# A change to a kernel

A Trainium2 kernel in raw Bass. Each change is traced through the code before it is run; then its result is given, and at the end why.

## The inputs

From the reference program:

~~~python
kernel_name = 'mk_xattn_ffn_d1_seqx_r8_a7a450'
~~~

The reference program's inputs, by name, type and shape:

~~~text
x: float32 [16, 128, 256]
ctx_1024: float32 [16, 128, 128]
L0_xattn_Wq: float32 [256, 2048]
L0_xattn_Wk: float32 [128, 2048]
L0_xattn_Wv: float32 [128, 2048]
L0_xattn_Wo: float32 [2048, 256]
L0_xattn_gq: float32 [128]
L0_xattn_gk: float32 [128]
L0_ffn_w_gate: float32 [1024, 256]
L0_ffn_w_up: float32 [1024, 256]
L0_ffn_w_down: float32 [256, 1024]
L0_ffn_ln_weight: float32 [1024]
~~~

## The kernel

This version passes the check below. Parts that the changes do not touch are left out, as marked.

~~~python
from contextlib import ExitStack
import concourse.bass as bass
from concourse import mybir
from concourse.alu_op_type import AluOpType as ALU
F32 = mybir.dt.float32
# ... lines 6 to 13 stand in the diff
H, D = 16, 128
INNER = H * D
FF = 1024
KT = DM // P
G, HG = 4, 4
GW = HG * D
NT = B * G
FJ = FF // P
# ... lines 22 to 25 left out
TINY = 1e-15
ROUND = 12582912.0
TOP = 4096.0
# ... lines 29 to 32 left out
P_SCALE = 32768.0
O_SHIFT = 2.0 ** -12
AT_SSQ, AT_TK, AT_S, AT_TP, AT_O, AT_E = 1, 2, 3, 4, 5, 6
# ... lines 36 to 38 left out
FW = 3 * KT * FF // F_CHUNKS
# ... lines 40 to 48 stand in the diff
    with stack:
        def sb(name, shape, dt=F32):
            return stack.enter_context(nc.sbuf_tensor(name, shape, dt))
        def pb(name, shape, dt=F32):
            return stack.enter_context(nc.psum_tensor(name, shape, dt))
        def sem(name):
            return stack.enter_context(nc.semaphore(name))
        xs = sb("xs", [P, B, DM])
        hT = sb("hT", [P, 2, KT, B * SQ], F16)
        wqs = sb("wqs", [P, 2, KT, INNER], F16)
        wks = sb("wks", [P, 2, INNER], F16)
        cTs = sb("cTs", [P, 2, B * SKV], F16)
        cs = sb("cs", [P, 2, B, CD], F16)
        As = sb("As", [P, 2, H, DM], F16)
        stage = sb("stage", [P, 6144])
        wq_f = stage[:, 0:KT * INNER].rearrange("p (k n) -> p k n", k=KT)
        wk_f = stage[:, KT * INNER:6144]
# ... lines 66 to 90 stand in the diff
        epsq = sb("epsq", [P, 1])
        epsk = sb("epsk", [P, 1])
# ... lines 93 to 121 stand in the diff
        KB, QB = KQ[:, 0:GW], KQ[:, GW:2 * GW]
        SB, OB = SO[:, 0:GW], SO[:, GW:2 * GW]
        TK = pb("TK", [P, 2 * GW], F16)
# ... lines 125 to 133 stand in the diff
        wvo_in = sem("wvo_in")
        g_in = sem("g_in")
        ffn_in = sem("ffn_in")
        consts = sem("consts")
        chain = sem("chain")
        pchain = sem("pchain")
# ... lines 140 to 160 stand in the diff
        k_ps = sem("k_ps")
# ... lines 162 to 175 left out
        qse_ok = sem("qse_ok")
        rq_ok = sem("rq_ok")
# ... lines 178 to 189 left out
        olo_ok = sem("olo_ok")
# ... lines 191 to 197 stand in the diff
        tern = raw[:, 0:3072].bitcast(F16)
        wgq = tern[:, 0:2048].rearrange("p (k n) -> p k n", k=KT)
        wuq = tern[:, 2048:4096].rearrange("p (k n) -> p k n", k=KT)
# ... lines 201 to 210 left out
                                           "hin", "hfa", "hcd"))
# ... lines 212 to 220 stand in the diff
        hjunk = slots(stage[:, 5 * FF:6 * FF].bitcast(F16), 2)
        wsum_ok = sem("wsum_ok")
        wgs_ok = sem("wgs_ok")
        wscl_ok = sem("wscl_ok")
# ... lines 225 to 278 left out
        def now(b, g):
            return G * b + g if isinstance(b, int) else -1
# ... lines 281 to 299 left out
        def group_cols(g):
            return slice(g * GW, (g + 1) * GW)
        splits = [(lambda i: cTs[:, i, 0:512], cT_f[:, 0:512], 1)]
# ... lines 303 to 327 stand in the diff
                sp.dma_start(out[t], fo[:, t % 2, :]).then_inc(stored[t % 2], 16)
            for i in range(2):
                sp.wait_ge(stored[i], 16 * B // 2)
# ... lines 331 to 360 stand in the diff
                pool.tensor_tensor(fvar[:, c], fvar[:, c], negh[:, c], ALU.pow).then_inc(f_rs, 1)
            def step(b, g):
                if live(b, g, 2):
# ... lines 364 to 366 left out
                    pool.tensor_tensor(rq[:, (g - 2) % 4, :], qse[:, s, :], negh[:, 0:HG],
                                       ALU.pow).then_inc(rq_ok, 1)
                if live(b, g, 2):
                    s = (g - 2) % 2
# ... lines 371 to 391 stand in the diff
                    need(pool, kn_ok, b, g, 0, 2)
                    pool.tensor_tensor(rk[:, s, :], kse[:, s, :], negh[:, 0:HG],
                                       ALU.pow).then_inc(rk_ok, 1)
                if live(b, g, 0):
                    s = g % 2
                    need(pool, qsq_ok, b, g, 0)
# ... lines 398 to 403 stand in the diff
                if now(b, g) == 3:
# ... lines 405 to 408 left out
                if live(b, g, 3, B):
# ... lines 410 to 412 left out
                    pool.tensor_tensor(hw[:, s, :], hh[:, s, :], lnr, ALU.mult).then_inc(f_hw, 1)
                    need(pool, f_va2, b, g, 3)
                    need(pool, f_s2, b, g, 3, 4)
                    pool.tensor_tensor(hrr[:, r, :], hva[:, r, :], negh[:, 0:1],
                                       ALU.pow).then_inc(f_rr, 1)
            steps(pool, step, ffn)
        @block.scalar
        def _(act):
# ... lines 421 to 464 stand in the diff
                    need(act, s_ps, b, g, 0, 4)
                    copy_scaled(qhl[:, g, 0, :], QB, gcol[:, 0:1])
# ... lines 467 to 469 left out
                    act.activation(qshl[:, s, 0, :], QB, ACT.Square, scale=SQ_SHIFT).then_inc(qsq_ok, 1)
                if live(b, g, 0):
                    s = g % 2
                    need(act, k_ps, b, g, 0)
# ... lines 474 to 481 stand in the diff
                    act.activation(stage[:, c], stage[:, c], ACT.Identity,
                                   scale=winv[:, bass.ds(b - 2, 1)], bias=roundc[:, 0:1]).then_inc(wr_ok, 1)
                if live(b, g, AT_O):
                    s = (g - AT_O) % 2
# ... lines 486 to 491 stand in the diff
                    need(act, kT_ps, b, g, 1, 2)
                    act.copy(khl[:, s, 0, :], kn[:, s, :]).then_inc(khi_ok, 1)
                if live(b, g, AT_S):
# ... lines 495 to 497 left out
                    for h in range(HG):
                        c = slice(h * SKV, (h + 1) * SKV)
                        ins = act.activation(pe[:, s, c], SB[:, c], ACT.Exp,
# ... lines 501 to 506 stand in the diff
                    need(act, f_hh, b, g, 3)
                    need(act, f_va2, b, g, 3, 4)
                    act.activation(hjunk[:, s, :], hh[:, s, :], ACT.Square,
                                   accum_out=hss[:, r, :]).then_inc(f_sq, 1)
                if live(b, g, AT_GU, B):
# ... lines 512 to 514 left out
                    act.activation(sil, KQ[:, :], ACT.Silu, scale=xcg[:, r, 0:1]).then_inc(f_sil, 1)
# ... lines 516 to 540 left out
        def _(dve):
            count = [0]
            def link(ins):
                count[0] += 1
                ins.then_inc(chain, 1)
                dve.wait_ge(chain, count[0])
            def statistics(i):
                c = slice(XB * i, XB * i + XB)
                dve.wait_ge(x_in[i], 16)
                for b in range(c.start, c.stop):
                    ins = dve.bn_stats(st6[:, b, :], xs[:, b, :])
                link(ins)
                for b in range(c.start, c.stop):
                    ins = dve.bn_aggr(mv[:, b, :], st6[:, b, :])
# ... lines 555 to 595 stand in the diff
            dve.tensor_scalar(epsq[:, :], scl[:, 0:1], scl[:, 0:1], Q_EPS * 2.0 ** -19, ALU.mult, ALU.mult)
# ... lines 597 to 605 stand in the diff
                    dst, src, n = splits[i]
                    dve.wait_ge(w_hi, i + 1)
# ... lines 608 to 615 stand in the diff
                    ins = dve.bn_aggr(mv[:, t, :], st6[:, t, :])
# ... lines 617 to 649 stand in the diff
                    need(dve, o_ps, b, g, 5, 2)
                    dve.tensor_copy(pT[:, s, :, :], TP[:, :].rearrange("p (a n) -> p a n", a=2)).then_inc(pT_ok, 1)
                if live(b, g, 4):
# ... lines 653 to 655 left out
                    dve.scalar_tensor_tensor(out=heads(pn[:, s, :]), in0=heads(pe[:, s, :]), scalar=P_SCALE,
                                             in1=spread(rinv[:, s, :], SKV), op0=ALU.mult,
                                             op1=ALU.mult).then_inc(pn_ok, 1)
# ... lines 659 to 663 left out
                if live(b, g, 0):
                    s = g % 2
                    need(dve, qsq_ok, b, g, 0)
                    dve.scalar_tensor_tensor(out=qhl[:, g, 1, :], in0=QB, scalar=gcol[:, 0:1],
                                             in1=qhl[:, g, 0, :], op0=ALU.mult,
                                             op1=ALU.subtract).then_inc(qlo_ok, 1)
                if live(b, g, AT_S):
                    s, r = (g - AT_S) % 2, (g - AT_S) % 4
                    need(dve, s_ps, b, g, AT_S)
                    dve.tensor_reduce(smax[:, s, :], heads(SB), axis=AX_X, op=ALU.max).then_inc(smax_ok, 1)
                if live(b, g, 0):
                    s = g % 2
                    need(dve, ksq_ok, b, g, 0)
# ... lines 677 to 682 stand in the diff
                    need(dve, rq_ok, b, g, AT_S)
                    need(dve, exp_ok, b, g, AT_S, 2)
                    dve.scalar_tensor_tensor(out=nbias[:, s, :], in0=smax[:, s, :], scalar=-1.0,
                                             in1=rq[:, r, :], op0=ALU.mult, op1=ALU.mult).then_inc(nb_ok, 1)
# ... lines 687 to 702 left out
                if live(b, g, 0):
# ... lines 704 to 706 left out
                    dve.tensor_tensor(heads(kn[:, s, :]), heads(KB), spread(rk[:, s, :], D),
                                      ALU.mult).then_inc(kn_ok, 1)
                if live(b, g, AT_SSQ):
                    s = (g - AT_SSQ) % 2
                    need(dve, ssq_ps, b, g, AT_SSQ)
# ... lines 712 to 728 stand in the diff
                                   ).then_inc(wscl_ok, 1)
                if now(b, g) == PREP_AT:
                    variances(ln_parts[0])
                if not isinstance(b, int) and g == 2:
                    c = bass.ds((b - 2) * FW, FW)
                    dve.wait_ge(wr_ok, b - 1)
                    dve.tensor_scalar(stage[:, c], stage[:, c], -ROUND, -1.0, ALU.add, ALU.max).then_inc(wcl_ok, 1)
# ... lines 736 to 739 left out
            def ffn(b, g):
# ... lines 741 to 747 left out
                if live(b, g, 4, B):
                    s, r = (g - 4) % 2, (g - 4) % SLOTS
                    need(dve, f_hw, b, g, 4)
                    dve.tensor_reduce(ham[:, r, :], hw[:, s, :], axis=AX_X, op=ALU.max,
                                      apply_absolute_value=True).then_inc(f_hm, 1)
# ... lines 753 to 772 left out
                if live(b, g, 0, B):
                    s, r = g % 2, g % SLOTS
                    need(dve, f_fx, b, g, 0)
                    dve.tensor_reduce(xam[:, r, :], fx[:, s, :], axis=AX_X, op=ALU.max,
                                      apply_absolute_value=True).then_inc(f_xm, 1)
# ... lines 778 to 811 left out
                if live(b, g, AT_DN, B):
# ... lines 813 to 816 left out
                    dve.scalar_tensor_tensor(out=fo[:, s, :], in0=EB[:, 0:DM], scalar=hcd[:, r, :],
                                             in1=xs[:, t, :], op0=ALU.mult, op1=ALU.add).then_inc(f_out, 1)
                if live(b, g, 4, B):
# ... lines 820 to 822 left out
                    dve.tensor_scalar(hq[:, s, :], hr[:, s, :], -ROUND, None, ALU.add).then_inc(f_hq, 1)
            steps(dve, step, ffn)
# ... lines 825 to 862 stand in the diff
                        c = slice((g * HG + h) * D, (g * HG + h + 1) * D)
                        for k in range(KT):
                            ins = pairs(te.matmul, QB[:, h * SQ:(h + 1) * SQ], lambda i: wqs[:, i, k, c],
                                        lambda j: hT[:, j, k, tok], k == 0, k == KT - 1)
                    ins.then_inc(q_ps, 1)
                if live(b, g, 0):
                    tok = bass.ds(b * SKV, SKV)
                    need(te, kn_ok, b, g, 0, 1)
                    pairs(te.matmul, KB, lambda i: cTs[:, i, tok],
                          lambda j: wks[:, j, g * GW:(g + 1) * GW], True, True).then_inc(k_ps, 1)
                if live(b, g, AT_S):
                    s, r = (g - AT_S) % 2, (g - AT_S) % 4
# ... lines 875 to 880 stand in the diff
                                    lambda j: kT[:, s, j, c], True, True)
                    ins.then_inc(s_ps, 1)
                if live(b, g, AT_O):
# ... lines 884 to 889 stand in the diff
                          True, True).then_inc(o_ps, 1)
                if live(b, g, AT_SSQ):
                    s = (g - AT_SSQ) % 2
                    need(te, qslo_ok, b, g, AT_SSQ)
                    need(te, qse_ok, b, g, AT_SSQ, 1)
                    for h in range(HG):
                        for a in range(2):
                            ins = te.matmul(MB[:, h:h + 1], lhsT=qshl[:, s, a, h * P:(h + 1) * P],
                                            rhs=ones[:, 0:1], start=a == 0, stop=a == 1)
# ... lines 899 to 908 stand in the diff
                    for h in range(HG):
                        ins = pairs(te.matmul, EB[:, 0:DM],
                                    lambda i: ohl[:, s, i, h * SQ:(h + 1) * SQ],
# ... lines 912 to 923 left out
                if live(b, g, AT_TP):
# ... lines 925 to 935 stand in the diff
                if now(b, g) == AT_T:
# ... lines 937 to 977 left out
_OUT = (B, SQ, DM)
def kernel(x, ctx_1024, L0_xattn_Wq, L0_xattn_Wk, L0_xattn_Wv, L0_xattn_Wo, L0_xattn_gq, L0_xattn_gk,
# ... lines 980 to 984 left out
    ctx = np.asarray(ctx_1024)
# ... lines 986 to 1001 left out
    args = [nc.dram_tensor(k, v.shape, mybir.dt.from_np(v.dtype), kind="ExternalInput").ap()
            for k, v in arrays.items()]
    args.append(nc.dram_tensor("out_0", _OUT, F32, kind="ExternalOutput").ap())
# ... lines 1005 to 1007 left out
~~~

## The check

Each version is built for the chip and then run in the instruction-level simulator with its race detector on. The run must end, and the outputs must be finite and agree with the reference within bounds. A version can fail by a data race, a semaphore race, a deadlock, NaN or inf, wrong values, a read of memory that it has not written, or a refusal by the build. The simulator fills memory that was never written with NaN and refuses most reads of bytes that still belong to an earlier tile. The race detector takes semaphore waits and drains, with what follows from them, as order. Queue order serves between TensorE's matmuls and transposes, except in the row-tile case below; on another engine it does not order a compute instruction's write after an earlier compute instruction's read, whatever the distance. It also counts as data races, when nothing orders them, two engines on one PSUM bank and 32-partition quadrant, reads included; two matmuls from different row tiles of one tiling mode into one bank and quadrant; and two Pool instructions in which different Q7 cores both read or both write the same 16 partitions, the cores being counted from each operand's start partition. A wait on an engine's compute instruction covers its earlier compute instructions. Most reads of SBUF or PSUM bytes last written under another tensor's name are refused, padding included.

## Change 1, to the kernel above

~~~diff
--- before.py
+++ after.py
@@ -6,8 +6,6 @@
 F16 = mybir.dt.float16
 ACT = mybir.ActivationFunctionType
 AX_X = mybir.AxisListType.X
-ABSMAX = bass.bass_isa.ReduceOp.absmax
-RADD = bass.bass_isa.ReduceOp.add
 P = 128
 B, SQ, DM = 16, 128, 256
 SKV, CD = 128, 128
@@ -40,9 +38,10 @@
 PREP_AT = NT
 LN_FIRST = (PREP_AT - AT_E - 1) // G
 XB = 4
-LN_SLOTS = 4
-WVO_AT = 13
-W_CHUNKS = 12
+W_CHUNKS = 6
+A_AT = {1: (0, 4), 2: (4, 8)}
+LN_AT = {-1: (0, 2), 0: (2, 4), 3: (4, 7), 4: (7, 8)}
+LN_BANK = (0, 1, 2, 3, 2, 3, 1, 3)
 SLOTS = 4
 def build_program(nc, x, ctx, ctxT, wq, wk, wvT, wo, gq, gk, wgT, wuT, wdT, lnw, out):
     stack = ExitStack()
@@ -66,25 +65,27 @@
         raw = sb("raw", [P, 4096])
         cT_f = raw[:, 0:B * SKV]
         c_f = raw[:, B * SKV:4096].rearrange("p (b n) -> p b n", b=B)
-        A_raw = sb("A_raw", [P, H * DM])
-        A_f = A_raw[:, :].rearrange("p (h n) -> p h n", h=H)
+        work = sb("work", [P, 8 * GW])
         wvo = sb("wvo", [P, 6144])
+        A_f = wvo[:, H * CD:6144].rearrange("p (h n) -> p h n", h=H)
         wvT_f = wvo[:, 0:H * CD].rearrange("p (h c) -> p h c", h=H)
         wo_f = wvo[:, H * CD:6144].rearrange("p (h n) -> p h n", h=H)
         ident = sb("ident", [P, P], F16)
         ones = sb("ones", [P, 2], F16)
+        ident_f = sb("ident_f", [P, P])
+        ones_f = sb("ones_f", [P, P])
         gqk = sb("gqk", [P, 2])
         st6 = sb("st6", [P, B, 6])
         mv = sb("mv", [P, B, 2])
         rstd = sb("rstd", [P, B])
         negh = sb("negh", [P, 16])
         amax = sb("amax", [P, 4])
-        wmax = sb("wmax", [P, W_CHUNKS])
-        gmax = sb("gmax", [P, 4])
+        wmax = sb("wmax", [P, KT])
+        gmax = sb("gmax", [P, 1])
+        gdiag = sb("gdiag", [P, 4])
         scl = sb("scl", [P, 4])
-        amaxA = sb("amaxA", [P, 4])
-        gmaxA4 = sb("gmaxA4", [P, 4])
-        gmaxA = sb("gmaxA", [P, 1])
+        amaxA = sb("amaxA", [P, 3])
+        gmaxA = sb("gmaxA", [P, 2])
         sclA = sb("sclA", [P, 1])
         gg = sb("gg", [P, 1])
         gcol = sb("gcol", [P, 1])
@@ -93,29 +94,30 @@
         mulq = sb("mulq", [P, 1])
         osc = sb("osc", [P, 1])
         tmp = sb("tmp", [P, 8])
-        kjunk = sb("kjunk", [P, 2, GW], F16)
+        kjunk = sb("kjunk", [P, GW], F16)
         kss = sb("kss", [P, 2, HG])
         kse = sb("kse", [P, 2, HG])
         rk = sb("rk", [P, 2, HG])
-        kn = wvo[:, 1 * 2 * GW:2 * 2 * GW].rearrange("p (s n) -> p s n", s=2)
+        kn = work[:, 0:2 * GW].rearrange("p (s n) -> p s n", s=2)
         khl = sb("khl", [P, 2, 2, GW], F16)
         kT = sb("kT", [P, 2, 2, GW], F16)
         qhl = sb("qhl", [P, 4, 2, GW], F16)
-        qsq = wvo[:, 2 * 2 * GW:3 * 2 * GW].rearrange("p (s n) -> p s n", s=2)
+        qsq = work[:, 2 * GW:4 * GW].rearrange("p (s n) -> p s n", s=2)
         qshl = sb("qshl", [P, 2, 2, GW], F16)
         qse = sb("qse", [P, 2, HG])
         rq = sb("rq", [P, 4, HG])
         smax = sb("smax", [P, 2, HG])
         nbias = sb("nbias", [P, 2, HG])
-        pe = wvo[:, 3 * 2 * GW:4 * 2 * GW].rearrange("p (s n) -> p s n", s=2)
+        pe = work[:, 4 * GW:6 * GW].rearrange("p (s n) -> p s n", s=2)
         psm = sb("psm", [P, 2, HG])
         rinv = sb("rinv", [P, 2, HG])
-        pn = wvo[:, 4 * 2 * GW:5 * 2 * GW].rearrange("p (s n) -> p s n", s=2)
+        pn = work[:, 6 * GW:8 * GW].rearrange("p (s n) -> p s n", s=2)
         phl = sb("phl", [P, 2, 2, GW], F16)
         pT = sb("pT", [P, 2, 2, GW], F16)
-        hf = A_raw[:, 0:LN_SLOTS * DM].rearrange("p (s n) -> p s n", s=LN_SLOTS)
-        hs = A_raw[:, LN_SLOTS * DM:2 * LN_SLOTS * DM].bitcast(F16).rearrange(
-            "p (s a n) -> p s a n", s=LN_SLOTS, a=2)
+        hf = work[:, 4 * GW:4 * GW + XB * DM].rearrange("p (s n) -> p s n", s=XB)
+        hf_late = wvo[:, 0:2 * XB * DM].rearrange("p (s n) -> p s n", s=2 * XB)
+        def hf_of(b):
+            return hf[:, b % XB, :] if b < 2 * XB else hf_late[:, b - 2 * XB, :]
         ohl = sb("ohl", [P, 2, 2, GW], F16)
         KQ = pb("KQ", [P, 2 * GW])
         SO = pb("SO", [P, 2 * GW])
@@ -125,9 +127,11 @@
         TP = pb("TP", [P, 2 * GW], F16)
         EB = pb("EB", [P, 512])
         MB = pb("MB", [P, 512])
-        A_banks = (SB, OB, EB[:, :], MB[:, :], KB, QB)
+        TKf, TPf = TK[:, :].bitcast(F32), TP[:, :].bitcast(F32)
+        A_banks = (OB, EB[:, :], TPf, SB)
+        LN_banks = (TKf, TPf, OB, EB[:, :])
         x_in = [sem(f"x_in{i}") for i in range(B // XB)]
-        wq_in = sem("wq_in")
+        wq_in = [sem(f"wq_in{i}") for i in range(KT)]
         wk_in = sem("wk_in")
         cT_in = sem("cT_in")
         c_in = sem("c_in")
@@ -140,21 +144,24 @@
         stats = sem("stats")
         rstd_ok = sem("rstd_ok")
         amax_ok = sem("amax_ok")
-        gmax_ok = sem("gmax_ok")
+        gT_ps = sem("gT_ps")
+        gdiag_ok = sem("gdiag_ok")
+        gmax_ps = sem("gmax_ps")
         scales_ok = sem("scales_ok")
         h_ok = sem("h_ok")
+        hT_ps = sem("hT_ps")
         hhi_ok = sem("hhi_ok")
         hlo_ok = sem("hlo_ok")
-        hT_ps = sem("hT_ps")
-        hT_ok = sem("hT_ok")
         w_hi = sem("w_hi")
         w_lo = sem("w_lo")
         c_hi = sem("c_hi")
         c_lo = sem("c_lo")
         A_ps = sem("A_ps")
-        A_cp = [sem(f"A_cp{i}") for i in range(2)]
+        A_cp = sem("A_cp")
         Amax_ok = sem("Amax_ok")
+        AT_ps = sem("AT_ps")
         AgM_ok = sem("AgM_ok")
+        AgM_ps = sem("AgM_ps")
         Ascl_ok = sem("Ascl_ok")
         A_hi = sem("A_hi")
         A_lo = sem("A_lo")
@@ -191,7 +198,6 @@
         e_ps = sem("e_ps")
         x1_ok = sem("x1_ok")
         absum = sb("absum", [P, 3])
-        gsum = sb("gsum", [P, 3])
         wmean = sb("wmean", [P, 3])
         winv = sb("winv", [P, F_CHUNKS])
         roundc = sb("roundc", [P, 1])
@@ -212,9 +218,9 @@
         xcg = sb("xcg", [P, SLOTS, 2])
         def slots(ap, n):
             return ap.rearrange("p (s n) -> p s n", s=n)
-        hh = slots(A_raw[:, 0:2 * FF], 2)
-        sil = A_raw[:, 2 * FF:3 * FF]
-        hqT = A_raw[:, 3 * FF:4 * FF].bitcast(F16).rearrange("p (s j n) -> p s j n", s=2, j=FJ)
+        hh = slots(work[:, 0:2 * FF], 2)
+        sil = work[:, 2 * FF:3 * FF]
+        hqT = work[:, 3 * FF:4 * FF].bitcast(F16).rearrange("p (s j n) -> p s j n", s=2, j=FJ)
         hw = slots(stage[:, 0:2 * FF], 2)
         hr = slots(stage[:, 2 * FF:4 * FF], 2)
         hq = slots(stage[:, 4 * FF:5 * FF].bitcast(F16), 2)
@@ -303,25 +309,30 @@
         for g in range(G):
             splits.append((part("k", group_cols(g)), wk_f[:, group_cols(g)], 2))
             splits.append((part("q", group_cols(g)), wq_f[:, :, group_cols(g)], 0))
-        splits.append((lambda i: cTs[:, i, 512:B * SKV], cT_f[:, 512:B * SKV], 1))
-        SPLIT_AT = {-1: (0, 3), 0: (3, 5), 1: (5, 7), 2: (7, 9), 3: (9, 10)}
-        W_SPLIT, CT_SPLIT = 9, 10
+        def c_cols(g):
+            return lambda i: cTs[:, i, group_cols(g)]
+        for g in range(1, G):
+            splits.append((c_cols(g), cT_f[:, group_cols(g)], 1))
+        SPLIT_AT = {-1: (0, 3), 0: (3, 5), 1: (5, 7), 2: (7, 9), 4: (9, 10), 5: (10, 11), 6: (11, 12)}
+        W_SPLIT, CT_SPLIT = 9, 12
         ln_parts = (slice(0, LN_FIRST), slice(LN_FIRST, B))
         @block.sync
         def _(sp):
-            for i in range(B // XB):
+            def x_load(i):
                 c = slice(XB * i, XB * i + XB)
                 sp.dma_start(xs[:, c, :], x[c].rearrange("b p n -> p b n")).then_inc(x_in[i], 16)
+            x_load(0)
             sp.dma_start(wk_f, wk).then_inc(wk_in, 16)
-            sp.dma_start(wvT_f, wvT.rearrange("(h d) c -> d h c", d=D)).then_inc(wvo_in, 16)
+            sp.dma_start(wq_f[:, 1, :], wq[P:2 * P]).then_inc(wq_in[1], 16)
+            for i in range(1, B // XB):
+                x_load(i)
             sp.dma_start(wo_f, wo.rearrange("(h d) n -> d h n", d=D)).then_inc(wvo_in, 16)
-            sp.dma_start(c_f, ctx.rearrange("b p n -> p b n")).then_inc(c_in, 16)
             sp.wait_ge(w_lo, W_SPLIT)
             for c, n, w in ((0, KT, wgT), (2048, KT, wuT), (4096, FJ, wdT)):
                 sp.dma_start(stage[:, c:c + 2048].rearrange("p (k n) -> p k n", k=n),
                              w.rearrange("(k p) n -> p k n", p=P)).then_inc(ffn_in, 16)
             sp.wait_ge(w_lo, CT_SPLIT)
-            sp.wait_ge(c_lo, 1)
+            sp.wait_ge(c_lo, B // XB)
             sp.dma_start(lnr, lnw.to_broadcast([P, FF])).then_inc(lnr_in, 16)
             for t in range(B):
                 sp.wait_ge(f_out, t + 1)
@@ -331,30 +342,26 @@
         @block.gpsimd
         def _(pool):
             pool.memset(ident[:, :], 0.0).then_inc(pchain, 1)
+            pool.memset(ident_f[:, :], 0.0).then_inc(pchain, 1)
             pool.memset(negh[:, :], -0.5).then_inc(consts, 1)
             pool.memset(ones[:, :], 1.0).then_inc(consts, 1)
+            pool.memset(ones_f[:, :], 1.0).then_inc(consts, 1)
             pool.memset(roundc[:, :], ROUND).then_inc(consts, 1)
-            pool.wait_ge(pchain, 1)
-            pool.affine_select(out=ident[:, :], in_=ident[:, :], compare_op=ALU.not_equal, fill=1.0,
-                               base=0, pattern=[[-1, P]], channel_multiplier=1).then_inc(consts, 1)
-            pool.wait_ge(consts, 4)
-            def roots(i):
+            pool.wait_ge(pchain, 2)
+            for eye in (ident, ident_f):
+                pool.affine_select(out=eye[:, :], in_=eye[:, :], compare_op=ALU.not_equal, fill=1.0,
+                                   base=0, pattern=[[-1, P]], channel_multiplier=1).then_inc(consts, 1)
+            pool.wait_ge(consts, 6)
+            def roots(lo, hi):
+                pool.wait_ge(stats, hi)
+                c = slice(XB * lo, XB * hi)
+                pool.tensor_tensor(rstd[:, c], rstd[:, c], negh[:, c], ALU.pow).then_inc(rstd_ok, 1)
+            roots(0, 1)
+            roots(1, 2)
+            def c_low(i):
                 c = slice(XB * i, XB * i + XB)
-                pool.wait_ge(stats, i + 1)
-                pool.tensor_tensor(rstd[:, c], rstd[:, c], negh[:, 0:XB], ALU.pow).then_inc(rstd_ok, 1)
-            roots(0)
-            for b in range(B):
-                if b % XB == 0 and b < B - XB:
-                    roots(b // XB + 1)
-                pool.wait_ge(hhi_ok, b + 1)
-                s = b % LN_SLOTS
-                pool.tensor_tensor(hs[:, s, 1, :], hf[:, s, :], hs[:, s, 0, :], ALU.subtract).then_inc(hlo_ok, 1)
-            pool.wait_ge(amax_ok, 1)
-            pool.partition_all_reduce(gmax[:, :], amax[:, :], P, ABSMAX).then_inc(gmax_ok, 1)
-            pool.wait_ge(scales_ok, 1)
-            pool.wait_ge(c_in, 16)
-            pool.tensor_scalar(cs[:, 0, :, :], c_f, scl[:, 1:2], None, ALU.mult)
-            pool.tensor_scalar(c_f, c_f, scl[:, 1:2], None, ALU.mult).then_inc(c_hi, 1)
+                pool.wait_ge(c_hi, i + 1)
+                pool.tensor_tensor(cs[:, 1, c, :], c_f[:, c, :], cs[:, 0, c, :], ALU.subtract).then_inc(c_lo, 1)
             def ffn_roots(i):
                 c = ln_parts[i]
                 pool.wait_ge(f_va, i + 1)
@@ -371,21 +378,12 @@
                     need(pool, khi_ok, b, g, 2)
                     pool.tensor_tensor(khl[:, s, 1, :], kn[:, s, :], khl[:, s, 0, :],
                                        ALU.subtract).then_inc(klo_ok, 1)
-                if now(b, g) == 1:
-                    pool.wait_ge(c_hi, 1)
-                    pool.tensor_tensor(cs[:, 1, :, :], c_f, cs[:, 0, :, :], ALU.subtract).then_inc(c_lo, 1)
-                if now(b, g) == 2:
-                    pool.wait_ge(Amax_ok, 2)
-                    pool.partition_all_reduce(gmaxA4[:, :], amaxA[:, :], P, ABSMAX).then_inc(AgM_ok, 1)
                 if live(b, g, 4):
                     s = (g - 4) % 2
                     need(pool, phi_ok, b, g, 4)
                     need(pool, pT_ps, b, g, 4, 2)
                     pool.tensor_tensor(phl[:, s, 1, :], pn[:, s, :], phl[:, s, 0, :],
                                        ALU.subtract).then_inc(plo_ok, 1)
-                if now(b, g) == 7:
-                    pool.wait_ge(wsum_ok, 3)
-                    pool.partition_all_reduce(gsum[:, :], absum[:, :], P, RADD).then_inc(wgs_ok, 1)
                 if live(b, g, 0):
                     s = g % 2
                     need(pool, kse_ok, b, g, 0)
@@ -398,6 +396,10 @@
                     need(pool, ssq_ps, b, g, 0, 2)
                     pool.tensor_tensor(qshl[:, s, 1, :], qsq[:, s, :], qshl[:, s, 0, :],
                                        ALU.subtract).then_inc(qslo_ok, 1)
+                if now(b, g) in range(1, 1 + B // XB):
+                    c_low(g - 1 if b == 0 else 3)
+                if now(b, g) == 2:
+                    roots(2, B // XB)
                 if now(b, g) == PREP_AT:
                     ffn_roots(0)
             def ffn(b, g):
@@ -421,44 +423,33 @@
             act.dma_start(cT_f, ctxT).then_inc(cT_in, 16)
             act.dma_start(gqk[:, 0:1], gq).then_inc(g_in, 16)
             act.dma_start(gqk[:, 1:2], gk).then_inc(g_in, 16)
-            act.dma_start(wq_f, wq.rearrange("(k p) n -> p k n", p=P)).then_inc(wq_in, 16)
+            act.dma_start(wq_f[:, 0, :], wq[0:P]).then_inc(wq_in[0], 16)
+            act.dma_start(wvT_f, wvT.rearrange("(h d) c -> d h c", d=D)).then_inc(wvo_in, 16)
+            act.dma_start(c_f, ctx.rearrange("b p n -> p b n")).then_inc(c_in, 16)
             def copy_scaled(o, i, s):
                 return act.activation(o, i, ACT.Copy, scale=s)
-            def h_high(b):
-                act.wait_ge(h_ok, b + 1)
-                if b >= LN_SLOTS:
-                    act.wait_ge(hT_ps, b - LN_SLOTS + 1)
-                act.copy(hs[:, b % LN_SLOTS, 0, :], hf[:, b % LN_SLOTS, :]).then_inc(hhi_ok, 1)
-            def h_out(b):
-                act.wait_ge(hT_ps, b + 1)
-                bank = (TK, TP)[b % 2]
-                act.copy(hT[:, :, :, b * SQ:(b + 1) * SQ],
-                         bank[:, 0:512].rearrange("p (a k n) -> p a k n", a=2, k=KT)).then_inc(hT_ok, 1)
-            for b in range(B):
-                h_high(b)
-                if b >= 2:
-                    h_out(b - 2)
-            h_out(B - 2)
-            h_out(B - 1)
-            def wvo_out(lo, hi):
-                for i in range(lo, hi, 2):
-                    act.wait_ge(A_ps, i + 1)
-                    act.copy(A_f[:, 2 * i:2 * i + 2, :],
-                             A_banks[i % 6].rearrange("p (h n) -> p h n", h=2)).then_inc(A_cp[0], 1)
-            wvo_out(0, 4)
+            def ln_high(at):
+                for i in range(*LN_AT.get(at, (0, 0))):
+                    act.wait_ge(hT_ps, i + 1)
+                    act.copy(hT[:, 0, :, 2 * i * SQ:(2 * i + 2) * SQ],
+                             LN_banks[LN_BANK[i]].rearrange("p (k n) -> p k n", k=KT)).then_inc(hhi_ok, 1)
+            ln_high(-1)
             act.wait_ge(scales_ok, 1)
             def split(at):
                 for dst, src, n in splits[slice(*SPLIT_AT.get(at, (0, 0)))]:
                     copy_scaled(dst(0), src, scl[:, n:n + 1]).then_inc(w_hi, 1)
             split(-1)
-            wvo_out(4, 8)
+            def c_high(i):
+                c = slice(XB * i, XB * i + XB)
+                act.wait_ge(c_in, 16)
+                copy_scaled(cs[:, 0, c, :], c_f[:, c, :], scl[:, 1:2])
+                copy_scaled(c_f[:, c, :], c_f[:, c, :], scl[:, 1:2]).then_inc(c_hi, 1)
+            def A_out(at):
+                for i in range(*A_AT.get(at, (0, 0))):
+                    act.wait_ge(A_ps, i + 1)
+                    act.copy(A_f[:, 2 * i:2 * i + 2, :],
+                             A_banks[i % 4].rearrange("p (h n) -> p h n", h=2)).then_inc(A_cp, 1)
             def step(b, g):
-                if now(b, g) in range(4):
-                    split(now(b, g))
-                if now(b, g) in range(4, 8):
-                    act.wait_ge(Ascl_ok, 1)
-                    hg = slice(g * HG, (g + 1) * HG)
-                    copy_scaled(As[:, 0, hg, :], A_f[:, hg, :], sclA[:, 0:1]).then_inc(A_hi, 1)
                 if live(b, g, 0):
                     s = g % 2
                     need(act, q_ps, b, g, 0)
@@ -474,8 +465,9 @@
                     need(act, kse_ok, b, g, 0, 2)
                     for h in range(HG):
                         c = slice(h * D, (h + 1) * D)
-                        ins = act.activation(kjunk[:, s, c], KB[:, c], ACT.Square, accum_out=kss[:, s, h:h + 1])
+                        ins = act.activation(kjunk[:, c], KB[:, c], ACT.Square, accum_out=kss[:, s, h:h + 1])
                     ins.then_inc(ksq_ok, 1)
+                split(now(b, g))
                 if not isinstance(b, int) and g == 0:
                     c = bass.ds((b - 2) * FW, FW)
                     act.wait_ge(wscl_ok, 1)
@@ -486,6 +478,7 @@
                     need(act, o_ps, b, g, AT_O)
                     need(act, e_ps, b, g, AT_O, 2)
                     act.activation(ohl[:, s, 0, :], OB, ACT.Copy, scale=O_SHIFT).then_inc(ohi_ok, 1)
+                ln_high(now(b, g) - 1 if now(b, g) > 0 else None)
                 if live(b, g, 1):
                     s = (g - 1) % 2
                     need(act, kn_ok, b, g, 1)
@@ -501,6 +494,13 @@
                                              scale=rq[:, (g - AT_S) % 4, h:h + 1],
                                              bias=nbias[:, s, h:h + 1], accum_out=psm[:, s, h:h + 1])
                     ins.then_inc(exp_ok, 1)
+                A_out(now(b, g))
+                if now(b, g) in range(B // XB):
+                    c_high(g)
+                if now(b, g) in range(3, 7):
+                    act.wait_ge(Ascl_ok, 1)
+                    hg = slice((4 * b + g - 3) * HG, (4 * b + g - 2) * HG)
+                    copy_scaled(As[:, 0, hg, :], A_f[:, hg, :], sclA[:, 0:1]).then_inc(A_hi, 1)
             def ffn(b, g):
                 if live(b, g, 3, B):
                     s, r = (g - 3) % 2, (g - 3) % SLOTS
@@ -555,41 +555,44 @@
                 link(ins)
                 dve.tensor_scalar(rstd[:, c], mv[:, c, 1], LN_EPS, H_SCALE ** -2, ALU.add,
                                   ALU.mult).then_inc(stats, 1)
-            def layernorm(i):
-                dve.wait_ge(rstd_ok, i + 1)
-                ins = None
-                for b in range(XB * i, XB * i + XB):
-                    if b >= LN_SLOTS:
-                        dve.wait_ge(hlo_ok, b - LN_SLOTS + 1)
-                    dve.tensor_scalar(hf[:, b % LN_SLOTS, :], xs[:, b, :], mv[:, b, 0:1], rstd[:, b:b + 1],
+            def layernorm(lo, hi):
+                for b in range(lo, hi):
+                    dve.wait_ge(rstd_ok, min(b // XB, 2) + 1)
+                    if b in (XB, XB + 2):
+                        dve.wait_ge(hT_ps, (b - XB) // 2 + 1)
+                    if b == 2 * XB:
+                        dve.wait_ge(A_ps, H // 2)
+                    dve.tensor_scalar(hf_of(b), xs[:, b, :], mv[:, b, 0:1], rstd[:, b:b + 1],
                                       ALU.subtract, ALU.mult).then_inc(h_ok, 1)
-                    for n in {2: (b,), 3: (2 * b - 24, 2 * b - 23)}.get(i, ()):
-                        dve.wait_ge(*((wk_in, 16) if n >= 8 else (wq_in, 16)))
-                        ins = dve.tensor_reduce(wmax[:, n:n + 1], stage[:, n * 512:(n + 1) * 512], axis=AX_X,
-                                                op=ALU.max, apply_absolute_value=True)
-                return ins
+            def amax_of(n, src):
+                return dve.tensor_reduce(amax[:, n:n + 1], src, axis=AX_X, op=ALU.max, apply_absolute_value=True)
             statistics(0)
-            statistics(1)
-            layernorm(0)
-            statistics(2)
-            layernorm(1)
-            statistics(3)
+            dve.wait_ge(cT_in, 16)
+            amax_of(1, cT_f)
+            layernorm(0, XB)
+            dve.wait_ge(wk_in, 16)
+            amax_of(2, wk_f)
             dve.wait_ge(g_in, 32)
             link(dve.tensor_tensor(gg[:, :], gqk[:, 0:1], gqk[:, 1:2], ALU.mult))
-            dve.tensor_reduce(amax[:, 3:4], gg[:, :], axis=AX_X, op=ALU.max, apply_absolute_value=True)
-            dve.wait_ge(cT_in, 16)
-            dve.tensor_reduce(amax[:, 1:2], cT_f, axis=AX_X, op=ALU.max, apply_absolute_value=True)
-            layernorm(2)
-            ins = layernorm(3)
+            amax_of(3, gg[:, :])
+            for k in range(KT):
+                dve.wait_ge(wq_in[k], 16)
+                ins = dve.tensor_reduce(wmax[:, k:k + 1], wq_f[:, k, :], axis=AX_X, op=ALU.max,
+                                        apply_absolute_value=True)
             link(ins)
-            dve.tensor_reduce(amax[:, 0:1], wmax[:, 0:8], axis=AX_X, op=ALU.max)
-            dve.tensor_reduce(amax[:, 2:3], wmax[:, 8:12], axis=AX_X, op=ALU.max).then_inc(amax_ok, 1)
-            def wvo_out(i):
-                dve.wait_ge(A_ps, i + 1)
-                dve.tensor_copy(A_f[:, 2 * i:2 * i + 2, :],
-                                A_banks[i % 6].rearrange("p (h n) -> p h n", h=2)).then_inc(A_cp[1], 1)
-            dve.wait_ge(gmax_ok, 1)
-            link(dve.tensor_scalar(tmp[:, 0:4], gmax[:, :], TINY, None, ALU.max))
+            dve.tensor_reduce(amax[:, 0:1], wmax[:, :], axis=AX_X, op=ALU.max).then_inc(amax_ok, 1)
+            def ln_low(at):
+                for i in range(*LN_AT.get(at, (0, 0))):
+                    dve.wait_ge(hhi_ok, i + 1)
+                    c = slice(2 * i * SQ, (2 * i + 2) * SQ)
+                    dve.tensor_tensor(hT[:, 1, :, c], LN_banks[LN_BANK[i]].rearrange("p (k n) -> p k n", k=KT),
+                                      hT[:, 0, :, c], ALU.subtract).then_inc(hlo_ok, 1)
+            ln_low(-1)
+            dve.wait_ge(gT_ps, 1)
+            link(dve.tensor_reduce(gmax[0:4, :], MB[0:4, P:2 * P], axis=AX_X, op=ALU.max))
+            dve.tensor_scalar(gdiag[0:4, :], ident_f[0:4, 0:4], gmax[0:4, 0:1], None, ALU.mult).then_inc(gdiag_ok, 1)
+            dve.wait_ge(gmax_ps, 1)
+            link(dve.tensor_scalar(tmp[:, 0:4], MB[:, 4:8], TINY, None, ALU.max))
             link(dve.reciprocal(tmp[:, 4:8], tmp[:, 0:4]))
             link(dve.tensor_scalar(scl[:, :], tmp[:, 4:8], TOP, None, ALU.mult))
             link(dve.tensor_scalar(epsk[:, :], scl[:, 1:2], scl[:, 2:3], None, ALU.mult))
@@ -597,9 +600,6 @@
             dve.tensor_scalar(mulq[:, :], tmp[:, 7:8], tmp[:, 7:8], 2.0 ** 32, ALU.mult, ALU.mult)
             link(dve.tensor_scalar(epsk[:, :], epsk[:, :], epsk[:, :], D * Q_EPS, ALU.mult, ALU.mult))
             dve.tensor_scalar(gcol[:, :], gg[:, :], tmp[:, 7:8], Q_SHIFT, ALU.mult, ALU.mult).then_inc(scales_ok, 1)
-            dve.wait_ge(hT_ps, B)
-            for i in range(1, 5, 2):
-                wvo_out(i)
             def split(at):
                 lo, hi = SPLIT_AT.get(at, (0, 0))
                 for i in range(lo, hi):
@@ -608,8 +608,14 @@
                     dve.scalar_tensor_tensor(out=dst(1), in0=src, scalar=scl[:, n:n + 1], in1=dst(0),
                                              op0=ALU.mult, op1=ALU.subtract).then_inc(w_lo, 1)
             split(-1)
-            for i in range(5, 8, 2):
-                wvo_out(i)
+            statistics(1)
+            def A_max(n):
+                dve.wait_ge(A_cp, 4 * n + 4)
+                ins = dve.tensor_reduce(amaxA[:, n:n + 1], wvo[:, H * CD + 2048 * n:H * CD + 2048 * n + 2048],
+                                        axis=AX_X, op=ALU.max, apply_absolute_value=True)
+                if n == 1:
+                    link(ins)
+                    dve.tensor_reduce(amaxA[:, 2:3], amaxA[:, 0:2], axis=AX_X, op=ALU.max).then_inc(Amax_ok, 1)
             def variances(c):
                 dve.wait_ge(f_st, c.stop)
                 for t in range(c.start, c.stop):
@@ -617,33 +623,15 @@
                 link(ins)
                 dve.tensor_scalar(fvar[:, c], mv[:, c, 1], LN_EPS, None, ALU.add).then_inc(f_va, 1)
             def step(b, g):
-                if now(b, g) in range(4):
-                    split(now(b, g))
+                if now(b, g) == 0:
+                    layernorm(XB, 2 * XB)
                 if now(b, g) == 3:
-                    dve.wait_ge(AgM_ok, 1)
-                    link(dve.tensor_reduce(gmaxA[:, :], gmaxA4[:, :], axis=AX_X, op=ALU.max))
-                    link(dve.tensor_scalar(gmaxA[:, :], gmaxA[:, :], TINY, None, ALU.max))
-                    link(dve.reciprocal(sclA[:, :], gmaxA[:, :]))
-                    link(dve.tensor_scalar(sclA[:, :], sclA[:, :], TOP, None, ALU.mult))
-                    link(dve.tensor_scalar(osc[:, :], scl[:, 1:2], sclA[:, :], P_SCALE * O_SHIFT,
-                                           ALU.mult, ALU.mult))
-                    dve.reciprocal(osc[:, :], osc[:, :]).then_inc(Ascl_ok, 1)
-                if now(b, g) in range(4, 8):
-                    dve.wait_ge(A_hi, g + 1)
-                    hg = slice(g * HG, (g + 1) * HG)
-                    dve.scalar_tensor_tensor(out=As[:, 1, hg, :], in0=A_f[:, hg, :], scalar=sclA[:, 0:1],
-                                             in1=As[:, 0, hg, :], op0=ALU.mult, op1=ALU.subtract).then_inc(A_lo, 1)
+                    layernorm(2 * XB, B)
+                    A_max(1)
                 if live(b, g, 4):
                     s = (g - 4) % 2
                     need(dve, exp_ok, b, g, 4)
                     dve.reciprocal(rinv[:, s, :], psm[:, s, :]).then_inc(rinv_ok, 1)
-                if now(b, g) in (1, 2):
-                    dve.wait_ge(A_cp[0], H // 4)
-                    dve.wait_ge(A_cp[1], H // 4)
-                    for n in (2 * g - 2, 2 * g - 1):
-                        ins = dve.tensor_reduce(amaxA[:, n:n + 1], A_raw[:, n * 1024:(n + 1) * 1024], axis=AX_X,
-                                                op=ALU.max, apply_absolute_value=True)
-                    ins.then_inc(Amax_ok, 1)
                 if live(b, g, 5):
                     s = (g - 5) % 2
                     need(dve, pT_ps, b, g, 5)
@@ -677,6 +665,7 @@
                     need(dve, rk_ok, b, g, 0, 2)
                     dve.tensor_scalar(kse[:, s, :], kss[:, s, :], epsk[:, 0:1], 2.0 ** -23,
                                       ALU.add, ALU.mult).then_inc(kse_ok, 1)
+                split(now(b, g))
                 if live(b, g, AT_S):
                     s, r = (g - AT_S) % 2, (g - AT_S) % 4
                     need(dve, smax_ok, b, g, AT_S)
@@ -712,17 +701,38 @@
                     need(dve, rq_ok, b, g, AT_SSQ, 2)
                     dve.tensor_scalar(qse[:, s, :], MB[:, 0:HG], epsq[:, 0:1], mulq[:, 0:1],
                                       ALU.add, ALU.mult).then_inc(qse_ok, 1)
+                ln_low(now(b, g) - 1 if now(b, g) > 0 else None)
+                if now(b, g) in (0, 1):
+                    statistics(now(b, g) + 2)
+                if now(b, g) == 2:
+                    A_max(0)
+                if now(b, g) == 3:
+                    dve.wait_ge(AT_ps, 1)
+                    dve.tensor_reduce(gmaxA[0:1, 0:1], MB[0:1, P:2 * P], axis=AX_X, op=ALU.max).then_inc(AgM_ok, 1)
+                    dve.wait_ge(AgM_ps, 1)
+                    link(dve.tensor_scalar(gmaxA[:, 1:2], MB[:, 4:5], TINY, None, ALU.max))
+                    link(dve.reciprocal(sclA[:, :], gmaxA[:, 1:2]))
+                    link(dve.tensor_scalar(sclA[:, :], sclA[:, :], TOP, None, ALU.mult))
+                    link(dve.tensor_scalar(osc[:, :], scl[:, 1:2], sclA[:, :], P_SCALE * O_SHIFT,
+                                           ALU.mult, ALU.mult))
+                    dve.reciprocal(osc[:, :], osc[:, :]).then_inc(Ascl_ok, 1)
+                if now(b, g) in range(4, 8):
+                    dve.wait_ge(A_hi, g + 1)
+                    hg = slice(g * HG, (g + 1) * HG)
+                    dve.scalar_tensor_tensor(out=As[:, 1, hg, :], in0=A_f[:, hg, :], scalar=sclA[:, 0:1],
+                                             in1=As[:, 0, hg, :], op0=ALU.mult, op1=ALU.subtract).then_inc(A_lo, 1)
                 if (g - AT_E - 1) % G == G - 1 and live(b, g, AT_E + 1):
                     bb = batch(b, g, AT_E + 1)
                     dve.wait_ge(x1_ok, bb + 1)
                     dve.bn_stats(st6[:, bb, :], xs[:, bb, :]).then_inc(f_st, 1)
-                if now(b, g) in (4, 5, 6):
+                if now(b, g) in (5, 6, 7):
                     dve.wait_ge(ffn_in, 48)
-                    dve.tensor_reduce(absum[:, g:g + 1], stage[:, g * 2048:(g + 1) * 2048], axis=AX_X,
+                    dve.tensor_reduce(absum[:, g - 1:g], stage[:, (g - 1) * 2048:g * 2048], axis=AX_X,
                                       op=ALU.add, apply_absolute_value=True).then_inc(wsum_ok, 1)
                 if now(b, g) == 7:
                     dve.wait_ge(wgs_ok, 1)
-                    link(dve.tensor_scalar(wmean[:, :], gsum[:, :], 1.0 / (DM * FF), 1e-5, ALU.mult, ALU.max))
+                    dve.wait_ge(c_lo, B // XB)
+                    link(dve.tensor_scalar(wmean[:, :], MB[:, 8:11], 1.0 / (DM * FF), 1e-5, ALU.mult, ALU.max))
                     n = F_CHUNKS // 3
                     dve.reciprocal(winv[:, :].rearrange("p (w n) -> p w n", n=n),
                                    wmean[:, :].rearrange("p (w a) -> p w a", a=1).to_broadcast([P, 3, n])
@@ -825,38 +835,36 @@
         @block.tensor
         def _(te):
             def wvo_product(i):
-                if i >= 6:
-                    te.wait_ge(A_cp[i % 2], (i - 6) // 2 + 1)
                 for j in range(2):
-                    ins = te.matmul(A_banks[i % 6][:, j * DM:(j + 1) * DM], lhsT=wvT_f[:, 2 * i + j, :],
+                    ins = te.matmul(A_banks[i % 4][:, j * DM:(j + 1) * DM], lhsT=wvT_f[:, 2 * i + j, :],
                                     rhs=wo_f[:, 2 * i + j, :], start=True, stop=True)
                 ins.then_inc(A_ps, 1)
-            te.wait_ge(consts, 4)
-            for b in range(B):
-                te.wait_ge(hlo_ok, b + 1)
-                if b >= 2:
-                    te.wait_ge(hT_ok, b - 1)
-                bank = (TK, TP)[b % 2]
-                for a in range(2):
+            te.wait_ge(consts, 6)
+            def ln_transposes(at):
+                for i in range(*LN_AT.get(at, (0, 0))):
+                    te.wait_ge(h_ok, 2 * i + 2)
+                    bank = LN_banks[LN_BANK[i]]
+                    if i == 7:
+                        te.wait_ge(hlo_ok, 6)
                     for k in range(KT):
-                        c = (a * KT + k) * P
-                        ins = te.transpose(bank[:, c:c + P], hs[:, b % LN_SLOTS, a, k * P:(k + 1) * P], ident[:, :])
-                ins.then_inc(hT_ps, 1)
-                if b == WVO_AT:
-                    te.wait_ge(wvo_in, 32)
-                if WVO_AT <= b < WVO_AT + 6:
-                    wvo_product(b - WVO_AT)
-            for i in range(B - WVO_AT, H // 2):
-                wvo_product(i)
-            te.wait_ge(hT_ok, B)
-            for s in A_cp:
-                te.wait_ge(s, H // 4)
+                        for j in range(2):
+                            c = (2 * k + j) * P
+                            ins = te.transpose(bank[:, c:c + P], hf_of(2 * i + j)[:, k * P:(k + 1) * P], ident_f[:, :])
+                    ins.then_inc(hT_ps, 1)
+            ln_transposes(-1)
+            te.wait_ge(amax_ok, 1)
+            te.transpose(MB[0:4, P:2 * P], amax[:, :], ident_f[:, :]).then_inc(gT_ps, 1)
+            te.wait_ge(gdiag_ok, 1)
+            te.matmul(MB[:, 4:8], lhsT=ones_f[0:4, :], rhs=gdiag[0:4, :], start=True, stop=True).then_inc(gmax_ps, 1)
+            te.wait_ge(scales_ok, 1)
+            te.wait_ge(hlo_ok, 2)
             def step(b, g):
                 if live(b, g, 0):
                     if now(b, g) in range(G):
                         te.wait_ge(w_lo, 3 + 2 * g)
-                    if now(b, g) == G:
+                    if now(b, g) == 2 * G - 1:
                         te.wait_ge(w_lo, CT_SPLIT)
+                        te.wait_ge(hlo_ok, B // 2)
                     tok = bass.ds(b * SKV, SKV)
                     need(te, qlo_ok, b, g, 0, 1)
                     for h in range(HG):
@@ -875,6 +883,8 @@
                     need(te, kT_ok, b, g, AT_S)
                     need(te, qlo_ok, b, g, AT_S)
                     need(te, exp_ok, b, g, AT_S, 1)
+                    if now(b, g) == AT_S:
+                        te.wait_ge(A_cp, H // 2)
                     for h in range(HG):
                         c = slice(h * P, (h + 1) * P)
                         ins = pairs(te.matmul, SB[:, c], lambda i: qhl[:, r, i, c],
@@ -884,6 +894,9 @@
                     s, bb = (g - AT_O) % 2, batch(b, g, AT_O)
                     if now(b, g) == AT_O:
                         te.wait_ge(c_lo, 1)
+                        te.wait_ge(hlo_ok, 5)
+                    if now(b, g) == 2 * G - 1:
+                        te.wait_ge(c_lo, B // XB)
                     need(te, pT_ok, b, g, AT_O)
                     need(te, olo_ok, b, g, AT_O, 1)
                     pairs(te.matmul, OB, lambda i: cs[:, i, bb, :], lambda j: pT[:, s, j, :],
@@ -899,10 +912,10 @@
                     ins.then_inc(ssq_ps, 1)
                 if live(b, g, AT_E):
                     gi, s = (g - AT_E) % G, (g - AT_E) % 2
+                    if now(b, g) in range(AT_E, AT_E + G):
+                        te.wait_ge(A_lo, gi + 1)
                     if now(b, g) == AT_E:
-                        te.wait_ge(A_lo, 1)
-                    if now(b, g) == AT_E + 1:
-                        te.wait_ge(A_lo, G)
+                        te.wait_ge(hlo_ok, B // 2)
                     if now(b, g) != AT_E and gi == 0:
                         te.wait_ge(x1_ok, batch(b, g, AT_E))
                     need(te, olo_ok, b, g, AT_E)
@@ -925,11 +938,31 @@
                     s = (g - AT_TP) % 2
                     need(te, plo_ok, b, g, AT_TP)
                     need(te, pT_ok, b, g, AT_TP, 1)
+                    if now(b, g) == AT_TP:
+                        te.wait_ge(hlo_ok, 7)
                     for a in range(2):
                         for h in range(HG):
                             c = a * GW + h * P
                             ins = te.transpose(TP[:, c:c + P], phl[:, s, a, h * P:(h + 1) * P], ident[:, :])
                     ins.then_inc(pT_ps, 1)
+                if now(b, g) == 1:
+                    te.wait_ge(wvo_in, 32)
+                    te.wait_ge(hlo_ok, 4)
+                for i in range(*A_AT.get(now(b, g), (0, 0))):
+                    if i >= 4:
+                        te.wait_ge(A_cp, i - 3)
+                    wvo_product(i)
+                if now(b, g) == 3:
+                    te.wait_ge(Amax_ok, 1)
+                    te.transpose(MB[0:1, P:2 * P], amaxA[:, 2:3], ident_f[:, :]).then_inc(AT_ps, 1)
+                    te.wait_ge(AgM_ok, 1)
+                    te.matmul(MB[:, 4:5], lhsT=ones_f[0:1, :], rhs=gmaxA[0:1, 0:1], start=True,
+                              stop=True).then_inc(AgM_ps, 1)
+                    te.wait_ge(A_cp, H // 2)
+                ln_transposes(now(b, g) if now(b, g) >= 0 else None)
+                if now(b, g) == 2 * G - 1:
+                    te.wait_ge(wsum_ok, 3)
+                    te.matmul(MB[:, 8:11], lhsT=ones_f[:, :], rhs=absum[:, :], start=True, stop=True).then_inc(wgs_ok, 1)
             def ffn(b, g):
                 if now(b, g) == AT_DN:
                     te.wait_ge(x1_ok, B)
~~~

### Trace

1. Hunks in order.
- Constants: `ABSMAX` and `RADD` go; `W_CHUNKS`=6; new `A_AT`, `LN_AT`, `LN_BANK`.
- SBUF: `A_raw` becomes `work` [P, 4096]; `A_f` moves onto `wvo`; new `ident_f`, `ones_f`, `gdiag`; `kjunk` falls to one slot; `hs` goes; `hf` lies on `work`, `hf_late` on `wvo`.
- PSUM: `A_banks` = OB, EB, TPf, SB; `LN_banks` = TKf, TPf, OB, EB.
- `splits`: the second cT part becomes three; `SPLIT_AT` has keys -1, 0, 1, 2, 4, 5, 6; `CT_SPLIT`=12.
- sync, Pool: loads reordered, `roots` and `c_low` staged, reductions across partitions removed.
- ACT: `ln_high`, `c_high`, `A_out` staged; `split(now(b, g))` called in each step.
- DVE: `layernorm`, `ln_low`, `A_max`, `statistics` staged; `split(now(b, g))` likewise.
- PE: fp32 transposes, reductions by matmul, products moved into steps 1 and 2.

2. Constants on Pool: `consts` receives negh, ones, ones_f, roundc and two `affine_select`s, six in all. PE waits `te.wait_ge(consts, 6)`. `pool.wait_ge(pchain, 2)` covers both identity memsets before the selects. DVE reads `ident_f` only after `gT_ps`, which PE issues past that wait.

3. The max over partitions: `te.transpose(MB[0:4, P:2 * P], amax[:, :], ident_f[:, :])` turns [128, 4] into [4, 128]. DVE reduces it to `gmax[0:4]`, makes a 4x4 diagonal, and a K=4 matmul of ones spreads it to `MB[:, 4:8]`. Each hand-over of bank MB has its wait (`gT_ps`, `gdiag_ok`, `gmax_ps`, then `scales_ok` on PE). The output is fp32 in PSUM, and DVE reads one PSUM operand per instruction, as the Trainium skill on PSUM requires.

4. LN slots: i=0,1 use TKf, TPf. `hf` has four slots; b=4 waits `hT_ps`>=1 and b=6 waits >=2, so old rows are read first. b=8 waits `A_ps`>=8 before overwriting `wvT_f`. Can that hang? Products 4 to 7 run at PE step 2 on `A_cp` 1 to 4, which ACT gives at step 1; DVE asks at step 3. `rstd_ok`>=3 comes from Pool step 2, fed by `statistics(2)` and `(3)` at DVE steps 0 and 1. No cycle appears.

5. A_f over wo_f: copy i writes heads 2i and 2i+1 after `act.wait_ge(A_ps, i + 1)`, exactly the heads product i read. Safe.

6. `As` heads: PE waits `A_lo`>=gi+1 for now in 6..9. Is b=2 in the loop, so that steps 8 and 9 lose the wait? `bass.ds((b - 2) * FW, FW)` under `not isinstance(b, int)` suggests so. At step 7, however, PE waits `wsum_ok`>=3; DVE issues that increment after the fourth `A_lo`, and a wait covers the engine's earlier instructions. Order holds.

7. `c_high`: the first activation reads `c_f[:, c, :]`, the second rewrites it in place on ACT with no wait between. Under the check's rule a queue does not order a write after an earlier read outside TensorE. That is a possible race at step 0; the removed Pool pair had the same shape, so how the detector treats this pair is not settled by the printed text.

8. The split call. Old code: `if now(b, g) in range(4):` and then `split(now(b, g))`, on both ACT and DVE. New code: bare `split(now(b, g))`. What does `now` return in the loop? `return G * b + g if isinstance(b, int) else -1`. So -1. What does -1 select? `SPLIT_AT = {-1: (0, 3), ...}`: splits 0, 1 and 2, not nothing. The default (0, 0) applies only to absent keys.

9. Is `step` reached with a non-integer b? The branches `if not isinstance(b, int) and g == 0:` in ACT's step and `g == 2` in DVE's step exist for that case. The neighbouring new calls guard it: `ln_high(now(b, g) - 1 if now(b, g) > 0 else None)` and `ln_transposes(now(b, g) if now(b, g) >= 0 else None)`. `A_out(now(b, g))` is harmless because `A_AT` has no -1. `split` has no such guard, so the three splits run again in all four steps of each loop trip.

10. Trace of b=2, g=0 (step 8). ACT, after its `ksq_ok`, rewrites `cTs[:, 0, 0:512]` from `cT_f` and the high parts of `wks` and `wqs` group 0 from `wk_f` and `wq_f`. `stage` by then holds FFN weights, loaded after `w_lo`>=9, so the new weights are wrong. DVE does `dve.wait_ge(w_hi, i + 1)`, i=0..2; `w_hi` is already 12, so the wait passes at once. DVE then reads `dst(0)` as `in1` while ACT rewrites it, with nothing ordering this trip's pair.

11. PE as reader: at step 9, b=2 reads `cTs` columns 256:384 through `lambda i: cTs[:, i, tok]`. Its `qlo_ok` wait traces back to ACT's `qsq_ok`, which precedes ACT's split in the code. The `qlo_ok` wait does not cover the rewritten high part. At g=0 of the next trip PE reads `wks` and `wqs` group 0, now overwritten.

12. Remaining places. `kjunk` with one slot: ACT's next `k_ps` follows `kn_ok`, hence the earlier `ksq_ok`; the writes are ordered. The c chunk indices give 0, 1, 2, 3 on both engines. `absum[:, g - 1:g]` at steps 5 to 7 gives columns 0 to 2. PE's step 7 matmul into `MB[:, 8:11]` is read by DVE after `wgs_ok`.

13. Weighing: the repeated split is certain in every loop trip. It yields unordered accesses to `cTs` between ACT and DVE, and would also spoil values; the waits that pass early let no deadlock arise from it. The race detector meets the unordered access before any comparison of outputs. The pair in step 7 points to the same class. The forecast is a data race.

Verdict before the run: it fails with a data race (chance of passing: 4 in 100).

### Result

The version failed with a data race.

~~~text
PsumBankConflict: PSUM bank conflict (core 0): DVE READ(MB) and the earlier PE WRITE(MB) both use PSUM bank 7, partitions 0-31, and nothing orders them: the earlier instruction is PE instruction #195 and engine DVE is only synchronized with PE instructions through #194.
Prior Instruction I-3132 :  PE Matmult wait:S[Amax_ok]>=1 out=[dt.float32@MB_set+128:[[512, 1], [1, 128]]] in=[dt.float32@ident_f_set:[[128, 128], [1, 128]], dt.float32@amaxA_set+2:[[3, 128], [1, 1]]] start_tensor_calc=True stop_tensor_calc=True is_transpose=True tile_size=(128, 32) tile_position=(0, 0)  update:S[AT_ps]++1
Current Instruction I-1558 : DVE TensorScalarPtr wait:S[rq_ok]>=1 out=[dt.float32@qse_set:[[8, 128], [1, 4]]] in=[dt.float32@MB_set:[[512, 128], [1, 4]], dt.float32@epsq_set:[[1, 128], [1, 1]], dt.float32@mulq_set:[[1, 128], [1, 1]]] op0=AluOpType.add reverse0=False op1=AluOpType.mult reverse1=False apply_transpose=False is_tensor_scalar_addr=False is_scalar_tensor_tensor=False is_tensor_tensor_scan=False negate_second_output=False  update:S[qse_ok]++1
~~~

## Trying a fix

The message sets PE #195, the `amaxA` transpose into `MB[0:1, P:2 * P]`, against the DVE `qse` read of `MB[:, 0:HG]`; DVE is synchronized with PE only through #194. At step 3 DVE signals `Amax_ok` from `A_max(1)`, early in its step and before `qse`, so `Amax_ok>=1` does not cover that read. The added transpose sets the fault off: PE must also wait for this step's `qse_ok`, after its own `ssq_ps`. Later DVE reads `MB[:, 4:5]`, while step 4's `need(te, qse_ok, b, g, AT_SSQ, 1)` covers only the earlier `qse`; an `Ascl_ok` wait orders that hand-back. Steps 8 to 11 name a separate fault, the loop's `split(-1)`; both calls need the guard their neighbours have.

~~~diff
--- before.py
+++ after.py
@@ -468,5 +468,5 @@
                         ins = act.activation(kjunk[:, c], KB[:, c], ACT.Square, accum_out=kss[:, s, h:h + 1])
                     ins.then_inc(ksq_ok, 1)
-                split(now(b, g))
+                split(now(b, g) if now(b, g) >= 0 else None)
                 if not isinstance(b, int) and g == 0:
                     c = bass.ds((b - 2) * FW, FW)
@@ -666,5 +666,5 @@
                     dve.tensor_scalar(kse[:, s, :], kss[:, s, :], epsk[:, 0:1], 2.0 ** -23,
                                       ALU.add, ALU.mult).then_inc(kse_ok, 1)
-                split(now(b, g))
+                split(now(b, g) if now(b, g) >= 0 else None)
                 if live(b, g, AT_S):
                     s, r = (g - AT_S) % 2, (g - AT_S) % 4
@@ -955,8 +955,10 @@
                 if now(b, g) == 3:
                     te.wait_ge(Amax_ok, 1)
+                    need(te, qse_ok, b, g, AT_SSQ)
                     te.transpose(MB[0:1, P:2 * P], amaxA[:, 2:3], ident_f[:, :]).then_inc(AT_ps, 1)
                     te.wait_ge(AgM_ok, 1)
                     te.matmul(MB[:, 4:5], lhsT=ones_f[0:1, :], rhs=gmaxA[0:1, 0:1], start=True,
                               stop=True).then_inc(AgM_ps, 1)
+                    te.wait_ge(Ascl_ok, 1)
                     te.wait_ge(A_cp, H // 2)
                 ln_transposes(now(b, g) if now(b, g) >= 0 else None)
~~~

The two PE waits order both hand-overs of `MB` at step 3. Neither should deadlock: DVE needs only `ssq_ps`, already issued, to reach `qse`, and only `AgM_ps` to reach `Ascl_ok`. The guarded key None selects no split, so the loop leaves weights alone. The remaining risk is the new `work` layout, where `hh`, `sil` and `hqT` lie over attention buffers and the FFN code is partly left out. A pass is more likely than not. Chance of passing: 77 in 100.

The patched version passed the check.

The run confirms that the four changed lines together pass; the patched version was not run on a chip. The try's list of waits is short: DVE also waits for `rq_ok` before `qse`, which Pool gives in step 2, and for `AT_ps` before `Ascl_ok`, which the transpose itself gives. The `qse_ok` wait cures the reported race. The `Ascl_ok` wait rests on a guess about the left-out `kT_ok` code, and no run tested it or the two guards alone. It gives up overlap of the step 3 `ln_transposes` with DVE's scale chain; before step 4's `ssq` write would do. No further place shows.

## Why change 1 failed

A PE write and a DVE read on one PSUM bank and quadrant must be ordered, one after the other, by a wait. `Amax_ok` is raised before the `qse` read, so it cannot stand for that read. The `rq_ok` and `ssq_ps` waits on DVE's side do not cover the transpose, and disjoint columns share the bank. The old kernel kept these reductions in SBUF with `partition_all_reduce`.

The rule is in the check and in the Trainium skill's PSUM page: a TensorE write and a VectorE read on one bank and quadrant at once raise `PSUM_COLLISION` and mostly return wrong data. A chip whose accesses overlap is harmed too.

The trace in hindsight. The class was reached by a wrong cause. Step 13 decided it from the repeated split: "The race detector meets the unordered access before any comparison". The access met first is the one on MB in step 3, before the loop's step 8.

Step 3 checked MB only in the prologue, and step 12 closed the step 7 matmul on `wgs_ok` alone; neither set the step 3 transpose against DVE's `qse` read. For step 7 the printed code supplies the rest: the third `wsum_ok` follows that step's `qse` read, and PE's step 8 write follows its `AT_O` wait on `pT_ok`, which DVE raises after reading `MB[:, 8:11]`.

The second fault, split called with -1, is real in the printed code (`now` returns -1). The patched version guards both calls; the effect of the fault alone was not run. Step 7's doubt closes for the checker: the patched version passed with the `c_high` pair unaltered. No number in the trace recounts differently.

To carry over. When work moves into a PSUM bank that another engine also uses, check that a wait orders each new access against every access of the other engine to that bank and quadrant, whatever the columns. A semaphore which the other engine raises before its access does not cover that access.
